# A change to a kernel

A Trainium2 kernel in raw Bass. Each change is traced through the code before it is run; then its result is given, and at the end why.

## The inputs

From the reference program:

~~~python
kernel_name = 'mk_perceiver_d4_seqx_r4_c803b6'
~~~

The reference program's inputs, by name, type and shape:

~~~text
x: float32 [2, 256, 256]
ctx_1024: float32 [2, 4096, 256]
L0_xattn_Wk: float32 [256, 256]
L0_xattn_Wv: float32 [256, 256]
L0_xattn_bv: float32 [256]
L0_xattn_Wq: float32 [256, 256]
L0_xattn_bq: float32 [256]
L0_xattn_Wo: float32 [256, 256]
L0_xattn_bo: float32 [256]
L0_attn_Wq: float32 [256, 256]
L0_attn_bq: float32 [256]
L0_attn_Wk: float32 [256, 256]
L0_attn_bk: float32 [256]
L0_attn_Wv: float32 [256, 256]
L0_attn_bv: float32 [256]
L0_attn_dist_emb: float32 [1023, 16]
L0_ffn_w_router: float32 [256, 8]
L0_ffn_w_up: float32 [7, 256, 1024]
L0_ffn_w_gate: float32 [7, 256, 1024]
L0_ffn_w_down: float32 [7, 1024, 256]
L0_ffn_ws_up: float32 [256, 1024]
L0_ffn_ws_gate: float32 [256, 1024]
L0_ffn_ws_down: float32 [1024, 256]
L1_xattn_ln_m_g: float32 [256]
L1_xattn_ln_m_b: float32 [256]
L1_xattn_ln_l_g: float32 [256]
L1_xattn_ln_l_b: float32 [256]
L1_xattn_Wq: float32 [256, 1024]
L1_xattn_Wkv: float32 [256, 2048]
L1_xattn_Wout: float32 [1024, 256]
L1_attn_Wq: float32 [256, 256]
L1_attn_Wk: float32 [256, 256]
L1_attn_Wv: float32 [256, 256]
L1_attn_Wo: float32 [256, 256]
L1_attn_Wbet: float32 [256, 16]
L1_attn_Wf: float32 [256, 16]
L1_attn_norm_w: float32 [256]
L1_ffn_Wg: float32 [256, 8]
L1_ffn_bg: float32 [8]
L1_ffn_W1: float32 [8, 256, 1024]
L1_ffn_b1: float32 [8, 1024]
L1_ffn_W2: float32 [8, 1024, 256]
L1_ffn_b2: float32 [8, 256]
L2_xattn_Wq: float32 [256, 256]
L2_xattn_bq: float32 [256]
L2_xattn_Wk: float32 [256, 256]
L2_xattn_bk: float32 [256]
L2_xattn_Wv: float32 [256, 256]
L2_xattn_bv: float32 [256]
L2_xattn_Wo: float32 [256, 256]
L2_xattn_bo: float32 [256]
L2_attn_ln1_g: float32 [256]
L2_attn_ln1_b: float32 [256]
L2_attn_Wqkv: float32 [256, 768]
L2_attn_bqkv: float32 [768]
L2_attn_Wo: float32 [256, 256]
L2_attn_bo: float32 [256]
L2_attn_ln2_g: float32 [256]
L2_attn_ln2_b: float32 [256]
L2_attn_W1: float32 [256, 1024]
L2_attn_b1: float32 [1024]
L2_attn_W2: float32 [1024, 256]
L2_attn_b2: float32 [256]
L2_ffn_expert_embeddings: float32 [8, 256]
L2_ffn_first_linear: float32 [8, 512, 256]
L2_ffn_second_linear: float32 [8, 256, 512]
L3_xattn_Wq: float32 [256, 256]
L3_xattn_bq: float32 [256]
L3_xattn_Wk: float32 [256, 256]
L3_xattn_bk: float32 [256]
L3_xattn_Wv: float32 [256, 256]
L3_xattn_bv: float32 [256]
L3_xattn_Wo: float32 [256, 256]
L3_xattn_bo: float32 [256]
L3_attn_W_in: float32 [1024, 256]
L3_attn_conv_w: float32 [512, 4]
L3_attn_conv_b: float32 [512]
L3_attn_W_x: float32 [96, 512]
L3_attn_W_dt: float32 [512, 64]
L3_attn_b_dt: float32 [512]
L3_attn_A_log: float32 [512, 16]
L3_attn_D_param: float32 [512]
L3_attn_W_out: float32 [256, 512]
L3_ffn_gate_w: float32 [16, 256]
L3_ffn_ws_in: float32 [256, 256]
L3_ffn_vs_in: float32 [256, 256]
L3_ffn_ws_out: float32 [256, 256]
L3_ffn_e_win: float32 [16, 256, 128]
L3_ffn_e_vin: float32 [16, 256, 128]
L3_ffn_e_wout: float32 [16, 128, 256]
~~~

## The kernel

This version passes the check below. Parts that the changes do not touch are left out, as marked.

~~~python
import itertools
from contextlib import ExitStack, contextmanager
import numpy as np
import concourse.bass as bass
from concourse import mybir
ALU = mybir.AluOpType
ACT = mybir.ActivationFunctionType
F32 = mybir.dt.float32
BF16 = mybir.dt.bfloat16
U32 = mybir.dt.uint32
AX = mybir.AxisListType.X
P = 128
B = 2
S = 256
# ... lines 15 to 57 left out
    def sb(self, name, shape, dt=F32):
        return self.held.enter_context(self.nc.sbuf_tensor(name, shape, dt))
# ... lines 60 to 63 left out
def keep_busy(nc, k, room, n):
    for _ in range(n):
        nc.tensor.matmul(room, k.ident[:, :], k.ident[:, :], start=True, stop=True, skip_group_check=True)
# ... lines 67 to 202 left out
def project_residual(nc, k, srcT, w, name, chunks=KC, bias=None, held=None):
    with Tensors(nc) as t, stage(nc, name + "_load", name + "_mm", name + "_sum") as (block, load, mm, summed):
# ... lines 205 to 223 left out
        def _(dve):
            if bias is not None:
                dve.wait_ge(here, loads)
                for i in range(TT):
                    last = nc.vector.tensor_tensor(k.X[:, i, :], k.X[:, i, :], br[:, :], ALU.add)
# ... lines 229 to 233 left out
def context_attention_one_head(nc, k, d):
    KT = CTX // P
    STEPS = KT // 2
# ... lines 237 to 241 left out
    with Tensors(nc) as t:
# ... lines 243 to 315 left out
        with Tensors(nc) as u, stage(nc, *["l0_" + n for n in names]) as (block, *sems):
# ... lines 317 to 323 left out
            pr = u.sb("l0_pr", [P, 2, 2, S])
# ... lines 325 to 370 left out
            def _(pe):
# ... lines 372 to 385 left out
                def scores(b, s):
# ... lines 387 to 398 left out
                    for qt in range(QT if s < 2 else 0):
                        nc.tensor.matmul(pss[:, a % 2, :, qt * P:(qt + 1) * P], k.onesb[:, :],
                                         dg[:, b, qt, :].unsqueeze(1).broadcast_to([P, 2, P]), start=(qt == 0), stop=False,
                                         skip_group_check=True)
# ... lines 403 to 532 left out
        with Tensors(nc) as u, stage(nc, "l0_o_turned", "l0_o_copied", "l0_o_mm", "l0_o_sum", "l0_o_vo_mm", "l0_o_vo") as (
# ... lines 534 to 556 left out
            def _(act):
                act.wait_ge(vo_mm, 1)
                nc.scalar.copy(wvo[:, :, :], pvo[:, 0, :, :]).then_inc(vo_copied, 1)
                for c in range(KC):
                    act.wait_ge(turned, c + 1)
                    nc.scalar.copy(OT[:, c, :], flip[:, c, :]).then_inc(copied, 1)
            @block.vector
            def _(dve):
                dve.wait_ge(vo_mm, 1)
                nc.vector.tensor_tensor(bvo[:, :], pvo[:, 1, 0, :], bo[:, :], ALU.add).then_inc(summed, 1)
                dve.wait_ge(summed, 1)
                nc.vector.tensor_tensor(k.X[:, :, :], k.X[:, :, :], bvo[:, :].unsqueeze(1).broadcast_to([P, TT, D]), ALU.add).then_inc(summed, 1)
                dve.wait_ge(summed, 2)
# ... lines 570 to 572 left out
def linear_T(nc, k, srcT, dstT, w, name, bias=None, out_chunks=KC, in_chunks=KC):
    with Tensors(nc) as t, stage(nc, name + "_load", name + "_mm", name + "_ev") as (block, load, mm, ev):
# ... lines 575 to 594 left out
        def _(act):
            act.wait_ge(load, loads)
            for m in range(out_chunks):
# ... lines 598 to 600 left out
                else:
                    nc.scalar.copy(dstT[:, m, :], ps[:, m % 2, :]).then_inc(ev, 1)
# ... lines 603 to 635 left out
def context_share(nc, k, d, cx, first, last, sems):
# ... lines 637 to 644 left out
    class Share:
# ... lines 646 to 681 left out
        def products(pe, weights=()):
# ... lines 683 to 707 left out
            def subtract(n, part):
                q, m = divmod(n, KC)
                pe.wait_ge((read1, read2)[part], n + 1)
                nc.tensor.matmul(cx.psk[:, n % 4, :], k.less[:, :], cx.kst[:, q % SRING, m, part, :], start=False, stop=True,
                                 skip_group_check=True).then_inc((part1, part2)[part], 1)
# ... lines 713 to 745 left out
def narrow_attention(nc, k, d, pre, KPd, Vd, OT):
    hd, UH, NU, VW, RING = HD16, 4, 4, HD16 + 1, 4
    STEPS = CTX // P
    SCALE = float(hd) ** -0.5
    UNITS = B * NU
# ... lines 751 to 762 left out
    with Tensors(nc) as u, stage(nc, *[pre + "_" + n for n in names]) as (block, *sems):
        (w_here, wv_here, q_mm, q_act, part1, part2, sel_mm, sel_in, masked, masked_more, scratch_out, qs_in, kh_in0, kh_in1, ks_in0, ks_in1, v_in0, v_in1, cleared,
         ones_rows, ones_in, c_here0, c_here1, c_here2, c_here3, v_mm, v_ev, v_out0, v_out1, v_out2, turn, turn_read, wide, wide_read, peak, scored, exps, averaged, o_copied, chain) = sems
# ... lines 766 to 784 left out
        pr = u.sb(pre + "_pr", [P, RING, UH, S])
# ... lines 786 to 800 left out
        def _(sp):
            def stack(n, which=range(3)):
                b, c, half = where(n)
# ... lines 804 to 811 left out
            def leading(n):
                b, c, half = where(n)
                for x in range(2):
                    sp.dma_start(KH[64 * x:64 * x + 64, n % 2, :], KPd[b, c][0][64 * half:64 * half + 64]).then_inc(kh_in[n % 2], 16)
# ... lines 816 to 864 left out
        def _(pe):
# ... lines 866 to 965 left out
            for m in range(KC):
                for c in range(KC):
                    i = nc.tensor.matmul(pss[:, m, :], w[:, c, m * P:(m + 1) * P], k.NT[:, c, :], start=(c == 0), stop=(c == KC - 1),
                                         skip_group_check=True)
                i.then_inc(q_mm, 1)
            for part in range(2):
                for m in range(KC):
                    pe.wait_ge(q_act, KC * part + m + 1)
                    nc.tensor.matmul(pss[:, m, :], k.less[:, :], qp[:, part, m, :], start=False, stop=True,
                                     skip_group_check=True).then_inc((part1, part2)[part], 1)
# ... lines 976 to 1016 left out
        def _(act):
# ... lines 1018 to 1022 left out
            for i in range(3, 2 * NU, 2):
                act.wait_ge(sel_mm, i + 1)
                nc.scalar.copy(QM[:, i // 2, 1, :], pss[:, 3, :]).then_inc(masked_more, 1)
# ... lines 1026 to 1040 left out
        def _(dve):
            links, taken = [0], [0]
            def link(i):
                links[0] += 1
                i.then_inc(chain, 1)
                dve.wait_ge(chain, links[0])
# ... lines 1047 to 1138 left out
def latent_attention(nc, k, d, pre, OT):
    hd, RING, GROUPS = HD64, 6, B * 4
    UNITS = KC * GROUPS
    KT = (CTX + S) // P
    STEPS = KT // 2
# ... lines 1144 to 1153 left out
    with Tensors(nc) as u_, stage(nc, *[pre + "_" + n for n in names]) as (block, *sems):
        (c_here0, c_here1, c_here2, c_here3, c_here4, c_here5, c_here6, c_here7, w_here, q_mm, q_ev, k_mm, k_ev, v_mm, v_ev, k_cast, peaks, peak_read, diag, rows, row_in,
         seeded, scored, exps, averaged, o_copied, sum_dve, sum_pool, den, den_read, o_done, chain) = sems
# ... lines 1157 to 1170 left out
        pr = u_.sb(pre + "_pr", [P, RING, 2, 2, S])
# ... lines 1172 to 1198 left out
        def averages_in(r):
            steps = range(max(0, 4 * r - 2), 4 * r + 2)
            u = ends_in(r)
            last = 4 * r - 1 if not filled(r) else STEPS * (u + 1) - 1 if u is not None and STEPS * (u + 1) - 1 <= 4 * r else -1
# ... lines 1203 to 1265 left out
        def _(pe):
# ... lines 1267 to 1302 left out
            def peak_products(z, qt):
                g, pieces = of_slot(z)
                for x, (m, j) in enumerate(pieces):
                    n = 512 // len(pieces)
                    for h in range(2):
                        half = slice(64 * h, 64 * h + 64)
# ... lines 1309 to 1314 left out
            def scores(a):
# ... lines 1316 to 1318 left out
                for e in range(2):
                    kt = 2 * s + e
                    for h in range(2):
                        half = slice(64 * h, 64 * h + 64)
                        keys = K[half, m, kt * P:(kt + 1) * P] if kt < CTX // P else KL[half, g % 2, m, e * P:(e + 1) * P]
                        i = nc.tensor.matmul(pss[:, 2 * (a % 2) + h, e * S:(e + 1) * S], keys, Q[half, g % 2, m, :], start=False, stop=True,
                                             skip_group_check=True)
# ... lines 1326 to 1338 left out
            def denominators(u):
                pe.wait_ge(sum_dve, STEPS * (u + 1))
# ... lines 1341 to 1433 left out
        def _(act):
            def evict_keys(z):
# ... lines 1436 to 1439 left out
                nc.scalar.copy(into, psm[:, key_bank(z), :]).then_inc(k_ev, 1)
            def evict_values(v):
                act.wait_ge(v_mm, v + 1)
                nc.scalar.copy(V[:, v % VRING, :, :, :].rearrange("p t h e -> p (t h e)"), psm[:, 2, :]).then_inc(v_ev, 1)
            def take_rows(u, bank):
                act.wait_ge(rows, u + 1)
                nc.scalar.copy(neg[:, u % 2, :, :].rearrange("p h q -> p (h q)"), psm[:, bank, :]).then_inc(row_in, 1)
# ... lines 1447 to 1453 left out
            def exponentials(a):
                act.wait_ge(scored, a + 1)
                if a >= RING:
                    act.wait_ge(averaged, a - RING + 1)
                    act.wait_ge(sum_dve, a - RING + 1)
# ... lines 1459 to 1462 left out
            def take_denominators(u):
# ... lines 1464 to 1466 left out
                nc.scalar.copy(rec[:, :], psm[:, 2, 0:S]).then_inc(den_read, 1)
# ... lines 1468 to 1504 left out
        def _(dve):
            links = [0]
            def link(i):
                links[0] += 1
                i.then_inc(chain, 1)
                dve.wait_ge(chain, links[0])
# ... lines 1511 to 1537 left out
            def sum_step(a):
# ... lines 1539 to 1545 left out
                else:
                    dve.wait_ge(sum_dve, a)
                    i = nc.vector.tensor_tensor(acc[:, n, 0, :, :], acc[:, n, 0, :, :], pr[:, a % RING, :, 0, :], ALU.add)
                i.then_inc(sum_dve, 1)
# ... lines 1550 to 1605 left out
def experts(nc, k, pieces, name, n_experts, chunks, body, kind, weights, b1=None):
# ... lines 1607 to 1610 left out
    STEPS = body * chunks
    NR = 2
    with nc.Fori(0, n_experts // body) as it, Tensors(nc) as t:
        with stage(nc, *[name + f"_load{i}" for i in range(PIECES)], name + "_w", name + "_in", name + "_act", name + "_hid",
# ... lines 1615 to 1624 left out
            def w_in(s, part, c):
                p, half = divmod(s, 2)
                o = (part * KC + c) * 2 * P + half * P
                return wt[:, p, o:o + P]
            def w_out(s):
                p, half = divmod(s, 2)
# ... lines 1631 to 1709 left out
def route(nc, k, d, name, E, kind, W, capacity=0, pos=None, loaded=None, held=None):
    K2 = kind in ("capacity_slots", "capacity_tokens")
    with Tensors(nc) as t, stage(nc, name + "_load", name + "_mm", name + "_chain", name + "_act", name + "_shifted", name + "_choices") as (
# ... lines 1713 to 1759 left out
        def _(dve):
            links = [0]
            def link(i):
                links[0] += 1
                i.then_inc(chain, 1)
                dve.wait_ge(chain, links[0])
# ... lines 1766 to 1837 left out
def layer0_ff(nc, k, d):
    E, CH, MT, RING = 8, 8, 10, 3
# ... lines 1840 to 1845 left out
    with Tensors(nc) as t:
# ... lines 1847 to 1873 left out
        with stage(nc, *[name + "_" + n for n in names]) as (block, *sems):
            (routed, ranked, chain, shifted, exped, choices, slots, tiles, x_in0, x_in1, turned, turn_ev, t_here0, t_here1, t_here2, s_mm, s_act, s_hid,
             s_down, s_added, t_mm, t_act, t_hid, t_down, y_ev, y_out) = sems
            moved, back = k.moved, k.back
# ... lines 1878 to 1906 left out
            py = t.ps(name + "_py", [P, 2, 512])
            pr = t.ps(name + "_pr", [P, 512])
# ... lines 1909 to 1936 left out
            def _(pool):
# ... lines 1938 to 1942 left out
                for i in range(TT):
                    pool.indirect_dma_start(Z[:, i, :], None, ys, bass.IndirectOffsetOnAxis(of_slot[:, i:i + 1], 0)).then_inc(back, 16)
# ... lines 1945 to 2020 left out
            def _(act):
# ... lines 2022 to 2026 left out
                def turned_out(j):
                    act.wait_ge(turned, j + 1)
                    nc.scalar.copy(XT[:, :, j * P:(j + 1) * P], (pt, pr)[j % 2][:, 0:KC * P].rearrange("p (c s) -> p c s", c=KC)).then_inc(turn_ev, 1)
# ... lines 2030 to 2044 left out
            def _(dve):
                links = [0]
                def link(i):
                    links[0] += 1
                    i.then_inc(chain, 1)
                    dve.wait_ge(chain, links[0])
# ... lines 2051 to 2093 left out
                for i in range(TT):
                    dve.wait_ge(s_down, i + 1)
                    nc.vector.tensor_tensor(k.X[:, i, :], py[:, i % 2, 0:D], k.X[:, i, :], ALU.add).then_inc(s_added, 1)
                dve.wait_ge(s_added, TT)
                for q in range(2 * MT):
                    j, half = divmod(q, 2)
# ... lines 2100 to 2104 left out
                    if half == 0 and j >= 1:
                        dve.wait_ge(t_down, j)
                        nc.vector.tensor_copy(Y[:, j - 1, :], py[:, (j - 1) % 2, 0:D]).then_inc(y_ev, 1)
                dve.wait_ge(t_down, MT)
                nc.vector.tensor_copy(Y[:, MT - 1, :], py[:, (MT - 1) % 2, 0:D]).then_inc(y_ev, 1)
                dve.wait_ge(back, 16 * TT)
# ... lines 2111 to 2126 left out
def layer1_ff(nc, k, d):
    E, CH, CAP = 8, 8, -(-12 * T * 2 // 80)
    CW, TAIL = 160, 32
    RING, PER = 6, CH // 2
    PW = 2 * (KC * P + D)
    GROUPS = ((0, 3), (3, 6), (6, 8))
    KT = E + 2
    name = "f1e"
    with Tensors(nc) as t:
# ... lines 2136 to 2157 left out
        with stage(nc, *[name + "_" + n for n in names]) as (block, *sems):
# ... lines 2159 to 2165 left out
            py = t.ps(name + "_py", [P, 2, 512])
# ... lines 2167 to 2282 left out
            def _(act):
                def copy_gathered(n):
                    e0, e1 = GROUPS[n]
                    act.wait_ge(gath, KC * n + 1)
                    nc.scalar.copy(XT[:, 0, e0 * CAP:e1 * CAP], po[:, KC * n % 4, 0:(e1 - e0) * CAP]).then_inc(gath_act, 1)
                def copy_turned(kt):
                    act.wait_ge(turned, kt + 1)
                    nc.scalar.copy(GT[:, kt, :], po[:, kt % 4, :]).then_inc(turn_ev, 1)
# ... lines 2291 to 2293 left out
                for e in range(E):
                    if e >= 4:
                        act.wait_ge(tail_mm, e // 4)
                    for ch in range(CH):
                        s = e * CH + ch
                        act.wait_ge(up_mm, s + 1)
                        nc.scalar.activation(hT[:, e % 4, ch, :], pin[:, s % 2, 0:CAP], ACT.Gelu_apprx_tanh, bias=bt[:, s:s + 1]).then_inc(gelu, 1)
# ... lines 2301 to 2307 left out
            def _(dve):
                def add_y(kt):
                    e = kt if kt < 4 else kt - 1
                    dve.wait_ge(down_mm, e + 1)
                    nc.vector.tensor_copy(Y[:, e, :], py[:, 0, 0:D]).then_inc(y_ev, 1)
# ... lines 2313 to 2335 left out
def layer2_ff(nc, k, d):
# ... lines 2337 to 2339 left out
    with Tensors(nc) as t:
# ... lines 2341 to 2359 left out
        with stage(nc, *[name + "_" + n for n in names]) as (block, *sems):
# ... lines 2361 to 2368 left out
            py = t.ps(name + "_py", [P, 2, 512])
# ... lines 2370 to 2438 left out
            def _(act):
                act.wait_ge(gath, 1)
                nc.scalar.copy(XT[:, 0, :], po[:, 0, :]).then_inc(gath_act, 1)
                for e in range(E):
                    act.wait_ge(up_mm, e + 1)
                    nc.scalar.activation(hT[:, e, :, :].rearrange("p c s -> p (c s)"), pin[:, e % 2, 0:CH * CAP], ACT.Relu).then_inc(hid, 1)
                    if e == 3:
                        for kt in range(KT):
                            act.wait_ge(turned, kt + 1)
                            nc.scalar.copy(GT[:, kt, :], po[:, kt, :]).then_inc(turn_ev, 1)
            @block.vector
            def _(dve):
# ... lines 2451 to 2455 left out
                for q in range(KT):
                    dve.wait_ge(down_mm, q + 1)
                    nc.vector.tensor_copy(Y[:, q, :], py[:, q % 2, 0:D]).then_inc(y_ev, 1)
# ... lines 2459 to 2567 left out
def self_attention(nc, k, d, pre, held, qT, kT, V, O, relative):
# ... lines 2569 to 2579 left out
    with Tensors(nc) as u:
        names = "masked scaled_keys rel_dve rel_act rel out0 out1 out2 out3 add0 add1 add2 add3 add4 add5 add6 add7 scored summed peak expd turned pT_done av evicted flipped chain scaled added".split()
        with stage(nc, *[pre + "_" + n for n in names]) as (block, *sems):
            (masked, scaled_keys, rel_dve, rel_act, rel, out0, out1, out2, out3, add0, add1, add2, add3, add4, add5, add6, add7, scored, summed, peak, expd, turned,
             pT_done, av, evicted, flipped, chain, scaled, added) = sems
# ... lines 2585 to 2588 left out
            pr = u.sb(pre + "_pr", [P, 2, QT, S])
# ... lines 2590 to 2610 left out
            def _(sp):
# ... lines 2612 to 2616 left out
                def shifted(n):
                    sp.wait_ge(outs[n % 4], 16 * (n // 4 + 1))
                    if n >= AR:
                        sp.wait_ge(summed, n - AR + 1)
# ... lines 2621 to 2649 left out
            def _(pe):
                def turn(n):
# ... lines 2652 to 2654 left out
                    for kt in range(QT):
                        for qt in range(QT):
                            m = nc.tensor.transpose(pst[:, n % 2, kt, qt, :], pr[:, n % 2, qt, kt * P:(kt + 1) * P], k.ident[:, :])
                    m.then_inc(turned, 1)
                def average(a):
# ... lines 2660 to 2662 left out
                    for kt in range(QT):
                        for r in range(2):
# ... lines 2665 to 2667 left out
                            m = nc.tensor.matmul(pso[x:x + 32, 0, 0:S], V[:, b * QT + kt, h * hd:h * hd + 32],
                                                 pT[:, r, kt, :, :].rearrange("p t q -> p (t q)"),
                                                 start=(kt == 0), stop=(kt == QT - 1), skip_group_check=True)
                    m.then_inc(av, 1)
                def flip(f):
                    pe.wait_ge(evicted, f + 1)
                    if f >= 1:
                        pe.wait_ge(scaled, QT * f)
                    for qt in range(QT):
                        m = nc.tensor.transpose(pso[:, 1, qt * P:(qt + 1) * P], avs[:, qt * P:(qt + 1) * P], k.ident[:, :])
                    m.then_inc(flipped, 1)
                def products(p, x):
# ... lines 2680 to 2682 left out
                    if 0 < p < LAG or p == 0 and x:
                        keep_busy(nc, k, pst[:, 0, 0, 0, :], 2)
# ... lines 2685 to 2687 left out
                    for r in range(2):
                        part = slice(64 * r, 64 * r + 64)
                        nc.tensor.matmul(psr[:, r, 0:RW], (qz, kz)[side][part, (2 * p + r) % MR, i * P:(i + 1) * P],
                                         emb[part, side, P * (1 - i):P * (1 - i) + RW], start=True, stop=True).then_inc(rel, 1)
                def added_terms(p):
                    for r in range(2):
                        n = 2 * p + r
                        pe.wait_ge(adds[n % AR], 16 * (n // AR + 1))
                        if n >= 2:
                            pe.wait_ge(summed, n - 1)
                        for qt in range(QT):
                            for kt in range(QT):
                                nc.tensor.matmul(pss[:, r, qt, kt * P:(kt + 1) * P], add[:, n % AR, 2 + kt, qt * P:(qt + 1) * P],
                                                 k.ident[:, :], is_transpose=True, start=(qt == 0 and kt == 0), stop=False, skip_group_check=True)
                def scores(p):
# ... lines 2703 to 2706 left out
                    else:
                        pe.wait_ge(masked, 2 * (p + 1))
                        if p >= 1:
                            pe.wait_ge(summed, 2 * p)
                    for qt in range(QT):
                        for r in range(2):
                            part = slice(64 * r, 64 * r + 64)
                            m = nc.tensor.matmul(pss[:, r, qt, :], qz[part, (2 * p + r) % MR, qt * P:(qt + 1) * P], keys[part, c, b * S:(b + 1) * S],
                                                 start=(qt == 0 and not relative), stop=True, skip_group_check=True)
                    m.then_inc(scored, 1)
                keep_busy(nc, k, pst[:, 0, 0, 0, :], 14 if relative else 6)
                if relative:
                    pe.wait_ge(load, 32)
                for p in range(PAIRS + LAG + 3):
# ... lines 2721 to 2725 left out
                    if relative and s == PAIRS - LAG:
                        pe.wait_ge(rel_act, 4 * PAIRS)
                        pe.wait_ge(rel_dve, 4 * PAIRS)
                        keep_busy(nc, k, psr[:, 0, 0:P], 10)
# ... lines 2730 to 2745 left out
                keep_busy(nc, k, psr[:, 0, 0:P], 8)
            @block.vector
            def _(dve):
                links = [0]
                def link(i):
                    links[0] += 1
                    i.then_inc(chain, 1)
                    dve.wait_ge(chain, links[0])
# ... lines 2754 to 2759 left out
                def total(n):
# ... lines 2761 to 2765 left out
                    nc.vector.tensor_tensor(sc[:, n % 4, :, :], pss[:, n % 2, :, :], add[:, n % AR, 0:QT, :] if relative else held.table[:, :, :], ALU.add).then_inc(summed, 1)
                    dve.wait_ge(summed, n + 1)
                    link(nc.vector.reduce_max(mx[:, n, :], sc[:, n % 4, :, :], AX))
                    nc.vector.tensor_scalar(nm[:, n, :], mx[:, n, :], -SC, None, ALU.mult).then_inc(peak, 1)
                def normalize(f):
# ... lines 2771 to 2774 left out
                    for qt in range(QT):
# ... lines 2776 to 2778 left out
                        if relative:
                            if f or qt:
                                dve.wait_ge(added, QT * f + qt)
                            nc.vector.tensor_tensor(quad[:, :, :, :], part, each, ALU.mult).then_inc(scaled, 1)
                            dve.wait_ge(scaled, QT * f + qt + 1)
                            nc.vector.tensor_tensor(o, o, quad[:, :, :, :], ALU.add).then_inc(added, 1)
                        else:
                            nc.vector.tensor_tensor(o, part, each, ALU.mult).then_inc(scaled, 1)
# ... lines 2787 to 2800 left out
            def _(act):
                def copy_row(p, x):
# ... lines 2803 to 2806 left out
                    nc.scalar.copy(rows[:, n % 4, x, :], psr[:, 0, 0:RW]).then_inc(rel_act, 1)
                def exponentials(n):
# ... lines 2809 to 2811 left out
                    for qt in range(QT):
                        nc.scalar.activation(pr[:, n % 2, qt, :], sc[:, n % 4, qt, :], ACT.Exp, bias=nm[:, n, qt:qt + 1], scale=SC,
                                             accum_out=sums[:, n, qt:qt + 1]).then_inc(expd, 1)
                def copy_turned(n):
# ... lines 2816 to 2818 left out
                    nc.scalar.copy(pT[:, n % 2, :, :, :], pst[:, n % 2, :, :, :]).then_inc(pT_done, 1)
                for p in range(PAIRS + LAG + 3):
# ... lines 2821 to 2837 left out
                    if 0 <= a < PAIRS and a % 2:
# ... lines 2839 to 2841 left out
                        nc.scalar.copy(avs[:, :], pso[:, 0, 0:S]).then_inc(evicted, 1)
# ... lines 2843 to 2867 left out
def rotate(nc, k, held, both, name):
    with Tensors(nc) as t, stage(nc, name + "_mm", name + "_a", name + "_b") as (block, mm, ca, cb):
# ... lines 2870 to 2874 left out
        def _(pe):
# ... lines 2876 to 2879 left out
            keep_busy(nc, k, spare[:, :], 16)
# ... lines 2881 to 2974 left out
def delta_blocks(nc, k, d, heads, gates, packed, own, cx, last):
    NB = GROUP // C8
    NG = S // GROUP
    with Tensors(nc) as t, stage(nc, "b_load", "b_zero", "b_chain", "b_prod", "b_used", "b_done", "b_out", *["bn_" + n for n in cx.SEMS]) as (
            block, load, zeroed, chain, prod, used, done, stored, *shared):
        share = context_share(nc, k, d, cx, 0, last, shared)
# ... lines 2981 to 2986 left out
        X = t.sb("b_X", [P, NB, C8, 2 * HD16])
# ... lines 2988 to 2994 left out
        WQ = slice(HD16, 2 * HD16)
        WA = slice(2 * HD16, 2 * HD16 + C8)
        WK = slice(2 * HD16 + C8, 3 * HD16 + C8)
# ... lines 2998 to 3019 left out
        def _(pool):
            nc.gpsimd.memset(H[:, :, :, :], 0.0).then_inc(zeroed, 1)
            pool.wait_ge(load, 64)
            for s in range(C8):
                nc.gpsimd.tensor_tensor(qp[:, s, :, s:C8, :], Q[:, :, s:C8, :],
                                        K[:, :, s, :].unsqueeze(2).broadcast_to([P, NB, C8 - s, HD16]), ALU.mult).then_inc(prod, 1)
        @block.scalar
        def _(act):
            for n in range(share.turns):
                if n == share.turns // 2:
                    act.wait_ge(zeroed, 3)
                    nc.scalar.copy(pk[:, :, C8, 0:HD16], E[:, :, C8 - 1, 0].unsqueeze(2).broadcast_to([P, NB, HD16])).then_inc(done, 1)
                share.reads(act, n)
        @block.vector
        def _(dve):
            links = [0]
            def link(i):
                links[0] += 1
                i.then_inc(chain, 1)
                dve.wait_ge(chain, links[0])
# ... lines 3040 to 3072 left out
            for s in range(C8):
                dve.wait_ge(prod, s + 1)
# ... lines 3075 to 3077 left out
def delta_chunks(nc, k, d, packed, own, oA, cx, first, last):
    NB, NG, PB = S // C8, S // GROUP, GROUP // C8
    WQA = slice(HD16, 2 * HD16 + C8)
    HALF = (HD16 + C8) // 2
    WK = slice(2 * HD16 + C8, 3 * HD16 + C8)
    UR, FEW = 8, 2
    with Tensors(nc) as t, stage(nc, "e_load", "e_load0", "e_load1", "e_load2", "e_load3", "e_zero", "e_chain", "e_own", "e_update", "e_state", "e_half", "e_prod", "e_out",
                                    *["en_" + n for n in cx.SEMS]) as (
            block, first_load, load0, load1, load2, load3, zero, chain, own_in, update, state, half, prod, out, *shared):
        load = (load0, load1, load2, load3)
        share = context_share(nc, k, d, cx, first, last, shared)
# ... lines 3089 to 3093 left out
        def tokens(c):
            return slice(c * C8, (c + 1) * C8)
# ... lines 3096 to 3100 left out
        def _(sp):
            def rows_of(first, last, here):
                span = slice(first * C8, last * C8)
                W = (last - first) * (C8 + 1)
                sp.dma_start(rows[:, first:last, :, :].rearrange("p c t e -> p (c t e)"),
                             packed[:, :, first * (C8 + 1):last * (C8 + 1), :].rearrange("b h s e -> (b h) (s e)").unsqueeze(1).broadcast_to([B * NH, VH, W * ROW])).then_inc(here, 16)
# ... lines 3107 to 3128 left out
        def _(act):
            def own_values(c):
# ... lines 3131 to 3133 left out
                nc.scalar.copy(pu[:, c % UR, :, 0:C8, HD16], u0[:, tokens(c), :].rearrange("p t v -> p v t")).then_inc(own_in, 1)
# ... lines 3135 to 3146 left out
        def _(dve):
            def outputs(c):
                dve.wait_ge(prod, c + 1)
                nc.vector.reduce_sum(oA[:, tokens(c), :], po[:, c % 3, :, :, 0:HALF], AX).then_inc(out, 1)
            nc.vector.memset(state_of(0), 0.0).then_inc(zero, 1)
            dve.wait_ge(zero, 1)
            for c in range(NB):
# ... lines 3154 to 3156 left out
                nc.vector.tensor_tensor(pu[:, c % UR, :, 0:C8 + 1, 0:HD16], rows[:, c, :, 0:HD16].unsqueeze(1).broadcast_to([P, VL, C8 + 1, HD16]),
                                        state_of(c).unsqueeze(2).broadcast_to([P, VL, C8 + 1, HD16]), ALU.mult).then_inc(chain, 1)
                if c >= 2:
                    outputs(c - 2)
                dve.wait_ge(chain, 2 * c + 1)
# ... lines 3162 to 3164 left out
                nc.vector.tensor_tensor(pu[:, c % UR, :, C8 + 1:2 * C8 + 1, 0:HD16], rows[:, c, 0:C8, WK].unsqueeze(1).broadcast_to([P, VL, C8, HD16]),
                                        updates_of(c).unsqueeze(3).broadcast_to([P, VL, C8, HD16]), ALU.mult).then_inc(chain, 1)
                dve.wait_ge(chain, 2 * c + 2)
# ... lines 3168 to 3171 left out
        def _(pool):
            for c in range(NB):
# ... lines 3174 to 3176 left out
                nc.gpsimd.tensor_tensor(po[:, c % 3, :, :, :], rows[:, c, 0:C8, WQA].unsqueeze(2).broadcast_to([P, C8, VL, HD16 + C8]),
                                        hist[:, c, :, :].unsqueeze(1).broadcast_to([P, C8, VL, HD16 + C8]), ALU.mult).then_inc(half, 1)
                pool.wait_ge(half, c + 1)
                nc.gpsimd.tensor_tensor(po[:, c % 3, :, :, 0:HALF], po[:, c % 3, :, :, 0:HALF], po[:, c % 3, :, :, HALF:2 * HALF],
                                        ALU.add).then_inc(prod, 1)
def layer1_self(nc, k, d):
    heads = nc.dram_tensor("delta_heads", (3, B, NH, S, HD16), F32, kind="Internal").ap()
    gates = nc.dram_tensor("delta_gates", (2, B, NH, S), F32, kind="Internal").ap()
    with Tensors(nc) as t:
# ... lines 3186 to 3280 left out
        with Tensors(nc) as u, stage(nc, "g_turned", "g_copied", "g_chain", "g_root") as (block, turned, copied, chain, root):
# ... lines 3282 to 3286 left out
            def _(pe):
                for i in range(QT):
                    for x in range(VL):
                        m = nc.tensor.transpose(ps[:, i, x, :], oA[:, i * P:(i + 1) * P, x], k.ident[:, :])
                    m.then_inc(turned, 1)
                keep_busy(nc, k, spare[:, :], 20)
            @block.vector
            def _(dve):
                links = [0]
                def link(i):
                    links[0] += 1
                    i.then_inc(chain, 1)
                    dve.wait_ge(chain, links[0])
# ... lines 3300 to 3321 left out
def layer3_self(nc, k, d):
    DI, NS, R, KW = 512, 16, 64, 4
    DC = DI // P
    XD = R + 2 * NS
    QB = T // P
    with Tensors(nc) as t:
# ... lines 3328 to 3333 left out
        w = t.sb("m_win", [P, KC, 2 * DI])
        wx = t.sb("n_wx", [P, DC, XD])
        wdt = t.sb("n_wdt", [R, DI])
        wo = projection_ahead(t, "mp", d, "m_wout", chunks=DC)
        cr = t.sb("m_cr", [P, NS, T])
        Bt = t.sb("m_Bt", [P, QB, NS])
# ... lines 3340 to 3348 left out
        with Tensors(nc) as u, stage(nc, "m_mm", "m_ev", "m_zero", "m_conv", "m_xc_done") as (block, mm, ev, zero, conv, xc_done):
# ... lines 3350 to 3359 left out
            def _(pe):
# ... lines 3361 to 3367 left out
                keep_busy(nc, k, spare[:, :], 18)
            @block.scalar
            def _(act):
                for m in range(2 * DC):
                    act.wait_ge(mm, m + 1)
                    if m < DC:
                        nc.scalar.copy(xp[:, m, :, KW - 1:KW - 1 + S], ps[:, m % 2, :].rearrange("p (b s) -> p b s", b=B)).then_inc(ev, 1)
# ... lines 3375 to 3381 left out
            def _(dve):
                nc.vector.memset(xp[:, :, :, 0:KW - 1], 0.0).then_inc(zero, 1)
                dve.wait_ge(zero, 1)
# ... lines 3385 to 3398 left out
        with Tensors(nc) as u, stage(nc, "n_mm", "n_ev", "n_dmm", "n_pre", "n_exp", "n_chain", "n_turned", "n_c_out") as (
                block, mm, ev, dmm, pre, expd, chain, turned, c_out):
# ... lines 3401 to 3406 left out
            pt = u.ps("n_pt", [P, QB, P])
# ... lines 3408 to 3417 left out
            def _(pe):
# ... lines 3419 to 3425 left out
                for x in range(QB):
                    m = nc.tensor.transpose(pt[:, x, 0:XD], dbl[:, x * P:(x + 1) * P], k.ident[0:XD, 0:XD])
                m.then_inc(turned, 1)
                pe.wait_ge(expd, 3)
                keep_busy(nc, k, spare[:, :], 24)
            @block.scalar
            def _(act):
                act.wait_ge(mm, 1)
                nc.scalar.copy(dbl[:, :], px[:, :]).then_inc(ev, 1)
                act.wait_ge(turned, 1)
                nc.scalar.copy(Bt[:, :, :], pt[:, :, R:R + NS])
                act.wait_ge(pre, 2)
                nc.scalar.activation(e[:, :, :], e[:, :, :], ACT.Exp, scale=-1.0).then_inc(expd, 1)
                act.wait_ge(pre, 3)
                nc.scalar.activation(ln[:, :, :], w1[:, :, :], ACT.Ln).then_inc(expd, 1)
                act.wait_ge(expd, 2)
                nc.scalar.activation(inv[:, :, :], ln[:, :, :], ACT.Exp, scale=-1.0).then_inc(expd, 1)
            @block.vector
            def _(dve):
                links = [0]
                def link(i):
                    links[0] += 1
                    i.then_inc(chain, 1)
                    dve.wait_ge(chain, links[0])
                for c in range(DC):
                    dve.wait_ge(dmm, c + 1)
                    i = nc.vector.tensor_scalar(dt[:, c, :], pd[:, c, :], par[:, c, 1:2], None, ALU.add)
                link(i)
                nc.vector.scalar_tensor_tensor(e[:, :, :], dt[:, :, :], -1.0, dt[:, :, :], ALU.mult, ALU.max).then_inc(pre, 1)
                dve.wait_ge(pre, 1)
                nc.vector.tensor_scalar(dt[:, :, :], dt[:, :, :], 0.0, None, ALU.max).then_inc(pre, 1)
                dve.wait_ge(expd, 1)
                nc.vector.tensor_scalar(w1[:, :, :], e[:, :, :], 1.0, None, ALU.add).then_inc(pre, 1)
                dve.wait_ge(pre, 3)
                link(nc.vector.scalar_tensor_tensor(e[:, :, :], w1[:, :, :], 1.0, e[:, :, :], ALU.subtract, ALU.subtract))
                dve.wait_ge(expd, 2)
                link(nc.vector.tensor_tensor(dt[:, :, :], dt[:, :, :], ln[:, :, :], ALU.add))
                dve.wait_ge(expd, 3)
                link(nc.vector.tensor_tensor(e[:, :, :], e[:, :, :], inv[:, :, :], ALU.mult))
                link(nc.vector.tensor_tensor(dt[:, :, :], dt[:, :, :], e[:, :, :], ALU.subtract))
# ... lines 3466 to 3473 stand in the diff
            weighed = u.sb("o_weighed", [P, 2, QB, DI])
# ... lines 3475 to 3480 stand in the diff
                x = 2 * (i % 2)
                return ring[:, i // 2 % 2, x:x + 2, :]
            def weigh(eng, i):
                return eng.tensor_tensor(of(pr, i), of(h, i), cr[:, i // 2, :].unsqueeze(1).broadcast_to([P, 2, T]), ALU.mult)
            @block.tensor
            def _(pe):
                for c in range(DC):
                    pe.wait_ge(dx_done, c + 1)
                    for x in range(QB):
                        m = nc.tensor.transpose(py[:, c, x * P:(x + 1) * P], dx[:, c, x * P:(x + 1) * P], k.ident[:, :])
                    m.then_inc(turned, 1)
                for i in range(UNITS + 3):
                    if i < UNITS:
                        n, hf = divmod(i, 2)
                        pe.wait_ge(scaled, n + 1)
                        if i >= 2:
                            pe.wait_ge(scan, i - 1)
                        for c in range(2):
                            for x in range(QB):
                                ch = (2 * hf + c) * P
                                m = nc.tensor.transpose(pb[:, hf, c, x * P:(x + 1) * P], weighed[:, n % 2, x, ch:ch + P], k.ident[:, :])
                        m.then_inc(bu_done, 1)
                    if i >= 3:
                        j = i - 3
                        if j < UNITS - 1:
                            pe.wait_ge(prod, j + 1)
# ... lines 3507 to 3514 stand in the diff
                def decays(i):
                    n, hf = divmod(i, 2)
                    if i >= 4:
                        act.wait_ge(scan, i - 3)
                    for c in range(2):
                        o = of(ab, i)[:, c, :].rearrange("p (b s) -> p b s", b=B)[:, :, 1:S]
                        by = dt[:, 2 * hf + c, :].rearrange("p (b s) -> p b s", b=B)[:, :, 1:S]
                        m = nc.scalar.activation(o, by, ACT.Exp, scale=A[:, 2 * hf + c, n:n + 1])
                    m.then_inc(abar, 1)
                act.wait_ge(zero, 1)
                for hf in range(2):
                    decays(hf)
                    act.wait_ge(turned, 2 * hf + 2)
                    nc.scalar.copy(dxT[:, 2 * hf + 1, :, :], py[:, 2 * hf + 1, :].rearrange("p (x q) -> p x q", x=QB)).then_inc(copied_act, 1)
                act.wait_ge(copied_dve, 2)
                act.wait_ge(copied_act, 2)
                for n in range(NS):
                    if n >= 2:
                        act.wait_ge(bu_done, 2 * (n - 1))
                    for x in range(QB):
                        m = nc.scalar.activation(weighed[:, n % 2, x, :].rearrange("p (c q) -> p c q", c=DC), dxT[:, :, x, :], ACT.Copy, scale=Bt[:, x, n:n + 1])
                    m.then_inc(scaled, 1)
# ... lines 3537 to 3542 stand in the diff
                    if i % (2 * CN) == 0:
                        pool.wait_ge(c_here[i // (2 * CN)], 16)
                    pool.wait_ge(scan, i + 1)
                    if i >= 4:
                        pool.wait_ge(summed, i - 3)
                    weigh(nc.gpsimd, i).then_inc(prod, 1)
            @block.vector
            def _(dve):
                nc.vector.memset(ab[:, :, :, :].rearrange("p r c (b s) -> p (r c b) s", b=B)[:, :, 0:1], 0.0).then_inc(zero, 1)
                for c in range(DC):
                    nc.vector.tensor_tensor(dx[:, c, :], dt[:, c, :], xc[:, c, :], ALU.mult).then_inc(dx_done, 1)
                for hf in range(2):
                    dve.wait_ge(turned, 2 * hf + 1)
                    nc.vector.tensor_copy(dxT[:, 2 * hf, :, :], py[:, 2 * hf, :].rearrange("p (x q) -> p x q", x=QB)).then_inc(copied_dve, 1)
                for c in range(DC):
                    nc.vector.tensor_scalar(y[:, c, :], xc[:, c, :], par[:, c, 2:3], None, ALU.mult).then_inc(skip, 1)
                for i in range(UNITS):
                    dve.wait_ge(abar, i + 1)
                    dve.wait_ge(bu_done, i + 1)
                    if i >= 4:
                        dve.wait_ge(prod, i - 3)
                    flat = "p c s -> p (c s)"
                    nc.vector.tensor_tensor_scan(of(h, i).rearrange(flat), of(ab, i).rearrange(flat), pb[:, i % 2, :, :].rearrange(flat),
                                                 0.0, ALU.mult, ALU.add).then_inc(scan, 1)
                dve.wait_ge(scan, UNITS)
# ... lines 3568 to 3578 stand in the diff
def scan_layouts(a, i, rows, cols, spread):
    n = "L1_attn_"
    a["d_w3"] = np.ascontiguousarray(np.stack([rows(i[n + w]) for w in ("Wq", "Wk", "Wv")], 1))
    a["d_wg"] = rows(np.concatenate([i[n + "Wf"], i[n + "Wbet"]], 1))
    a["d_norm_w"] = spread(i[n + "norm_w"])
    a["d_wo"] = rows(i[n + "Wo"])
    two = np.ones((P, 1), np.float32)
    two[NH:2 * NH] = 2
    a["twos"] = two
    n = "L3_attn_"
    a["m_win"] = rows(i[n + "W_in"].T)
    def lane(v):
        return np.ascontiguousarray(v.reshape(4, P, -1).transpose(1, 0, 2))
    a["m_par"] = np.concatenate([lane(i[n + "conv_b"]), lane(i[n + "b_dt"]), lane(i[n + "D_param"]), lane(i[n + "conv_w"])], 2)
    a["m_A_log"] = lane(i[n + "A_log"])
    a["m_wx"], a["m_wdt"], a["m_wout"] = rows(i[n + "W_x"].T), np.ascontiguousarray(i[n + "W_dt"].T), rows(i[n + "W_out"].T)
class Kernel:
    pass
def program(nc, d, out):
    k = Kernel()
    NUMBERS["now"] = Numbers(nc)
    with Tensors(nc) as t:
        k.moved, k.back = t.sem("rows_moved"), t.sem("rows_back")
        k.X = t.sb("X", [P, TT, D])
        k.N = t.sb("N", [P, TT, D])
        k.NT = t.sb("NT", [P, KC, T])
        k.ident = t.sb("ident", [P, P])
        k.onesb = t.sb("ones_bf16", [P, P], BF16)
# ... lines 3607 to 3610 left out
        with stage(nc, "x_load", "unused") as (block, load, _unused):
            @block.sync
            def _(sp):
                sp.dma_start(k.X[:, :, :], d["x"]).then_inc(load, 16)
                sp.dma_start(k.ident[:, :], d["ident"]).then_inc(load, 16)
# ... lines 3616 to 3623 left out
            def _(dve):
                dve.wait_ge(load, 64)
                nc.vector.tensor_scalar(k.less[:, :], k.ident[:, :], -1.0, None, ALU.mult)
# ... lines 3627 to 3636 left out
def layouts(inp):
# ... lines 3638 to 3649 left out
    a["ident"] = np.eye(P, dtype=np.float32)
# ... lines 3651 to 3668 left out
~~~

## The check

Each version is built for the chip and then run in the instruction-level simulator with its race detector on. The run must end, and the outputs must be finite and agree with the reference within bounds. A version can fail by a data race, a semaphore race, a deadlock, NaN or inf, wrong values, a read of memory that it has not written, or a refusal by the build. The simulator fills memory that was never written with NaN and refuses most reads of bytes that still belong to an earlier tile.

## Change 1, to the kernel above

~~~diff
--- before.py
+++ after.py
@@ -3466,8 +3466,8 @@
                 nc.vector.tensor_scalar(A[:, :, :], A[:, :, :], -1.0, None, ALU.mult)
         y = t.sb("m_y", [P, DC, T])
         with Tensors(nc) as u, stage(nc, "o_zero", "o_dx", "o_turned", "o_copied_dve", "o_copied_act", "o_scaled", "o_abar", "o_bu", "o_scan", "o_prod",
-                                     "o_last", "o_sum", "o_skip", "o_chain") as (
-                block, zero, dx_done, turned, copied_dve, copied_act, scaled, abar, bu_done, scan, prod, last, summed, skip, chain):
+                                     "o_last", "o_sum", "o_sum_dve", "o_sum_act", "o_back", "o_skip", "o_chain") as (
+                block, zero, dx_done, turned, copied_dve, copied_act, scaled, abar, bu_done, scan, prod, last, summed, sum_dve, sum_act, back, skip, chain):
             UNITS = 2 * NS
             dx = u.sb("o_dxs", [P, DC, T])
             dxT = u.sb("o_dxT", [P, DC, QB, P])
@@ -3475,6 +3475,7 @@
             ab = u.sb("o_ab", [P, 2, DC, T])
             h = u.sb("o_h", [P, 2, DC, T])
             pr = u.sb("o_pr", [P, 2, DC, T])
+            yT = u.sb("o_yT", [P, QB, DI])
             pb = u.ps("o_pb", [P, 2, 2, T])
             py = u.ps("o_py", [P, DC, T])
             def of(ring, i):
@@ -3507,8 +3508,18 @@
                         else:
                             pe.wait_ge(last, 1)
                         for c in range(2):
-                            m = nc.tensor.matmul(py[:, 2 * (j % 2) + c, :], k.ident[:, :], of(pr, j)[:, c, :], start=(j < 2), stop=(j >= UNITS - 2))
+                            ch = (2 * (j % 2) + c) * P
+                            for x in range(QB):
+                                m = nc.tensor.matmul(py[:, x, ch:ch + P], of(pr, j)[:, c, x * P:(x + 1) * P], k.ident[:, :],
+                                                     is_transpose=True, start=(j == 0 and c == 0), stop=(j >= UNITS - 2), skip_group_check=True)
                         m.then_inc(summed, 1)
+                for hf in range(2):
+                    pe.wait_ge(sum_dve, hf + 1)
+                    pe.wait_ge(sum_act, hf + 1)
+                    for c in range(2):
+                        for x in range(QB):
+                            m = nc.tensor.transpose(pb[:, hf, c, x * P:(x + 1) * P], yT[:, x, (2 * hf + c) * P:(2 * hf + c + 1) * P], k.ident[:, :])
+                    m.then_inc(back, 1)
                 keep_busy(nc, k, pb[:, 0, 0, 0:P], 16)
             @block.scalar
             def _(act):
@@ -3537,6 +3548,10 @@
                     if n + 1 < NS:
                         decays(2 * n + 2)
                         decays(2 * n + 3)
+                act.wait_ge(summed, UNITS)
+                for hf in range(2):
+                    half = slice(2 * hf * P, 2 * (hf + 1) * P)
+                    nc.scalar.copy(yT[:, 2:4, half], py[:, 2:4, half]).then_inc(sum_act, 1)
             @block.gpsimd
             def _(pool):
                 for i in range(UNITS - 1):
@@ -3568,11 +3583,15 @@
                 dve.wait_ge(summed, UNITS - 4)
                 dve.wait_ge(c_here[3], 16)
                 weigh(nc.vector, UNITS - 1).then_inc(last, 1)
+                dve.wait_ge(summed, UNITS)
+                for hf in range(2):
+                    half = slice(2 * hf * P, 2 * (hf + 1) * P)
+                    nc.vector.tensor_copy(yT[:, 0:2, half], py[:, 0:2, half]).then_inc(sum_dve, 1)
                 dve.wait_ge(skip, DC)
                 for hf in range(2):
                     part = slice(2 * hf, 2 * hf + 2)
-                    dve.wait_ge(summed, UNITS - 1 + hf)
-                    nc.vector.tensor_tensor(y[:, part, :], py[:, part, :], y[:, part, :], ALU.add).then_inc(chain, 1)
+                    dve.wait_ge(back, hf + 1)
+                    nc.vector.tensor_tensor(y[:, part, :], pb[:, hf, :, :], y[:, part, :], ALU.add).then_inc(chain, 1)
                     dve.wait_ge(chain, hf + 1)
                     nc.vector.tensor_tensor(y[:, part, :], y[:, part, :], zs[:, part, :], ALU.mult)
         project_residual(nc, k, y, None, "mp", chunks=DC, held=wo)
~~~

### Trace

1. The diff, hunk by hunk.
- Hunk 1 adds the semaphores `o_sum_dve`, `o_sum_act` and `o_back`, with matching names in the tuple.
- Hunk 2 adds the SBUF tensor `yT`, `[P, QB, DI]` fp32.
- Hunk 3 (PE) replaces the accumulating identity matmul into `py` with accumulating transposes of `pr` blocks. It then adds a second pass that transposes `yT` into `pb[:, hf]` and increments `back`. The context line `keep_busy(nc, k, pb[:, 0, 0, 0:P], 16)` follows it.
- Hunk 4 (ACT) copies `py[:, 2:4, half]` into `yT[:, 2:4, half]` and increments `sum_act`.
- Hunk 5 (DVE) copies `py[:, 0:2, half]` into `yT[:, 0:2, half]` and increments `sum_dve`. The final add now waits on `back` and reads `pb[:, hf, :, :]` where it read `py`.

2. Names and shapes. The old tuple had 14 names after `block`; the new one has 17, and the string list grows by the same three in the same positions. `yT` is 4 × 512 × 4 = 8192 bytes per partition. The other totals sit in unprinted lines, so the sum cannot be formed; the growth is one 8 KiB tensor. `pb` is 2 × 2 × 512 fp32, four banks, and `py` is 4 × 512 fp32, four banks. PSUM allocation does not grow.

3. Do the new transposes accumulate into the right cells? With j=0, `ch` is 0 and then 128. At c=0, `start` is True for x=0..3, each in its own bank of `py`, so each bank's bits are cleared once over all four quadrants and columns 0:128 are overwritten. At c=1 `start` is False and columns 128:256 have clear bits, so they are overwritten. With j=1, `ch` is 256 and 384, again clear and overwritten. With j=2, `ch` returns to 0 and the bits are set, so the block adds. A middle trip, j=16, adds to columns 0:256; the last, j=31, adds to 256:512. The Trainium skill's PSUM page says that transposes of 1- or 2-byte elements never accumulate, and that an fp32 transpose sets the bits. It does not plainly say for trn2 that an fp32 transpose adds. These operands are fp32, so the stated exclusion does not catch them; a small doubt remains.

4. Can the first start at j=0 overwrite `py` while the `dxT` copies still read it? PE waits `prod` ≥ 1. That product follows `scan` ≥ 1, which follows `bu_done` ≥ 1, which follows `scaled` ≥ 1. ACT increments `scaled` only after `act.wait_ge(copied_dve, 2)` and `act.wait_ge(copied_act, 2)`. All four copies are finished, so this closes.

5. Is the `pr` ring still safe? `of` gives four slots. Pool waits `summed` ≥ i-3 from i=4 on, and `summed` is incremented by the last transpose of unit j. The tensor engine page states that matmuls complete in program order, so the last increment covers all eight transposes of the unit. For j=31 PE waits `last`, set by DVE's `weigh`. Thus `summed` reaches 32 = UNITS after j=31.

6. The evacuation. ACT and DVE each wait `summed` ≥ 32. DVE reads banks 0 and 1 of `py`, ACT reads banks 2 and 3, so the two engines share no bank. They write disjoint x slices of `yT`: 0:2 and 2:4. For hf=0 `half` is 0:256, for hf=1 it is 256:512. ACT's wait stands after its n loop, and nothing PE needs to reach `summed` 32 depends on ACT later. No cycle appears.

7. The transpose back. PE waits `sum_dve` ≥ hf+1 and `sum_act` ≥ hf+1, then reads `yT[:, x, (2*hf+c)*P : ...]`, all inside the half just copied, x=0..3. The output `pb[:, hf, c, x*P:(x+1)*P]` holds channels on partitions and tokens along the row, which matches `y[:, part, :]`. Is `pb` free of the scans? DVE passes `dve.wait_ge(scan, UNITS)` before its copies, so `sum_dve` ≥ 1 implies that every scan has finished reading `pb`. That write-after-read closes.

8. The final add. DVE waits `back` ≥ 1 and then reads `pb[:, 0, :, :]`, banks 0 and 1 of `pb`; then `back` ≥ 2 and reads `pb[:, 1, :, :]`. What writes `pb` after the transposes? The next PE instruction is `keep_busy(nc, k, pb[:, 0, 0, 0:P], 16)`. Its body issues 16 matmuls `nc.tensor.matmul(room, k.ident[:, :], k.ident[:, :], start=True, ...)`, each writing the identity into `pb[:, 0, 0, 0:128]` on all 128 partitions.

9. Is there a wait between DVE's read of `pb[:, 0]` and those writes? The PE waits after `summed` are `sum_dve` ≥ 1, `sum_act` ≥ 1, `sum_dve` ≥ 2 and `sum_act` ≥ 2. DVE's second `sum_dve` increment belongs to the copy for hf=1, which DVE issues before `dve.wait_ge(back, hf + 1)`. ACT's two increments come from copies of `py`. None of them follows the add. PE has no wait on `chain`, which is the semaphore that the add increments. `back` orders the hf=0 transposes before the read, but nothing orders the read before the keep-warm matmuls.

10. Timeline by hand. DVE finishes both copies, so `sum_dve` = 2, and waits for `back` = 1. PE does hf=0 (8 transposes, `back` = 1). DVE then starts reading 1024 elements per partition from `pb[:, 0]`. PE does hf=1 at once if `sum_act` is 2, another 8 transposes into the other two banks, and then writes the identity into bank 0 of `pb`. At about 1 element per cycle, DVE's read is roughly 1 µs, and eight 128-column transposes are of similar length or shorter, so overlap is likely. Whatever the timing, the pair is unordered: a PE write against a DVE read in the same bank and quadrants, over the very bytes that hold channels 0:128, tokens 0:128. The PSUM page names that as a collision; a late read would also return identity values.

11. Was this line harmless earlier? Before the change, `pb` was only read by the scans. PE reached `keep_busy` after the j=31 matmul, hence after `last`, which DVE issues after `dve.wait_ge(scan, UNITS)`. The final add read `py`, so `pb` was spare room. Moving the result into `pb` removed that property without touching the line.

12. Remaining places. The semaphores `sum_dve`, `sum_act` and `back` each have one incrementing engine and at most two increments, with waits at 1 and 2, so no ambiguous wait arises. ACT's `nc.scalar.copy` and DVE's `tensor_copy` read PSUM and write SBUF in fp32, legal for both engines. The final add has one PSUM input and one SBUF input, within the one-PSUM-tensor limit.

13. Weighing. The unordered pair in step 9 exists on every schedule: keep-warm matmuls into `pb[:, 0, 0, 0:P]` against DVE's read of `pb[:, 0, :, :]`. The race detector should report it as a data race. The doubt on accumulating fp32 transposes would give wrong values and is only possible. The forecast is a data race on `pb`.

Verdict before the run: it fails with a data race (chance of passing: 4 in 100).

### Result

The version failed with a data race.

~~~text
PsumBankConflict: PSUM bank conflict (core 0): DVE READ(o_pb) and the earlier PE WRITE(o_pb) both use PSUM bank 0, partitions 0-31, and nothing orders them: the earlier instruction is PE instruction #13235 and engine DVE is only synchronized with PE instructions through #13221.
Prior Instruction I-36322 :  PE Matmult out=[dt.float32@o_pb_set:[[2048, 128], [1, 128]]] in=[dt.float32@ident_set:[[128, 128], [1, 128]], dt.float32@ident_set:[[128, 128], [1, 128]]] start_tensor_calc=True stop_tensor_calc=True tile_size=(128, 128) tile_position=(0, 0) 
Current Instruction I-36758 : DVE TensorTensor wait:S[o_back]>=1 out=[dt.float32@m_y_set:[[2048, 128], [1, 1024]]] in=[dt.float32@o_pb_set:[[2048, 128], [1, 1024]], dt.float32@m_y_set:[[2048, 128], [1, 1024]]] op=AluOpType.add  update:S[o_chain]++1
~~~

## Trying a fix

Step 9 found this fault. The current instruction is DVE's add for `hf` = 0, released by `o_back` ≥ 1 and synchronized with PE only through #13221; #13235 is a keep-warm matmul writing identity into `o_pb` bank 0. The spare room must move to a bank already drained.

~~~diff
--- before.py
+++ after.py
@@ -3521,5 +3521,5 @@
                             m = nc.tensor.transpose(pb[:, hf, c, x * P:(x + 1) * P], yT[:, x, (2 * hf + c) * P:(2 * hf + c + 1) * P], k.ident[:, :])
                     m.then_inc(back, 1)
-                keep_busy(nc, k, pb[:, 0, 0, 0:P], 16)
+                keep_busy(nc, k, py[:, 0, 0:P], 16)
             @block.scalar
             def _(act):
~~~

PE has waited for `sum_dve` ≥ 2 and `sum_act` ≥ 2 before the keep-warm matmuls, so every copy out of `py` is finished and nothing later reads it. The adds then share no bank with later PE writes. No count or space changes. The remaining risk is wrong values, hidden by the race until now, if fp32 transposes do not accumulate into `py` as the change assumes; that is a modest doubt. Chance of passing: 91 in 100.

The patched version passed the check.

The pass confirms that spare room in `py` closes the race, and that in the simulator the transposes accumulate as the change assumes; the patched version was not run on a chip. The patch cures the fault: it adds no wait, changes only the target of the keep-warm matmuls and gives up no part of the change. DVE's first add may still overlap PE's transposes for hf=1, which write other banks. Moving the room was not the only remedy, as the try's "must" suggests: a PE wait for `chain` ≥ 1 before `keep_busy` would also order the pair. The printed lines show no second place to mend.

## Why change 1 failed

The rule that decides the case is that no two engines may access one PSUM bank and quadrant unordered; it comes from the Trainium skill's PSUM page. Before the change the scans were the only readers of `pb`, and `last` follows `dve.wait_ge(scan, UNITS)`.

A chip would be exposed too: by the page, a collision raises an error and mostly returns wrong data, and a late read would meet the identity. Not run.

The trace in hindsight. Step 9 decided it, and it holds: no PE wait follows DVE's add. Step 10's durations are an estimate, and the verdict does not need them; step 2's space sum could not be formed, and the run showed no shortage. Step 3's doubt about accumulating fp32 transposes is answered for the simulator, since the patched version keeps those lines and agrees with the reference; for the chip it stays open.

To carry over. When a change moves a result into a PSUM buffer that was spare, check every later dummy or keep-warm matmul that still targets that buffer, and find the wait that places it after the new reader; where there is none, add one or move the matmul to a bank whose last read it already follows.
